# A change to a kernel

A Trainium2 kernel in raw Bass for eight cores. Each change is traced through the code before it is run; then its result is given, and at the end why.

## The inputs

From the reference program:

~~~python
kernel_name = 'mk_sandwich_d1_jaxref_1024_8283ee'
def setup_inputs(seed: int = 0):
    np.random.seed(seed)
    _w = jnp.asarray
    def _L0_attn_setup():
        import jax, jax.numpy as jnp
        import numpy as np
        D_MODEL = 1024
        N_HEADS = 16
        HEAD_DIM = 64
        WINDOW = 512
        ROPE_BASE = 10000.0
        def _rope_tables(L, hd, dtype):
            inv_freq = 1.0 / ROPE_BASE ** (jnp.arange(0, hd, 2, dtype=jnp.float32) / hd)
            freqs = jnp.arange(L, dtype=jnp.float32)[:, None] * inv_freq[None, :]
            cos = jnp.repeat(jnp.cos(freqs), 2, axis=-1).astype(dtype)
            sin = jnp.repeat(jnp.sin(freqs), 2, axis=-1).astype(dtype)
            return (cos, sin)
        def _rotate_half(x):
            x1 = x[..., ::2]
            x2 = x[..., 1::2]
            return jnp.stack((-x2, x1), axis=-1).reshape(x.shape)
        key = jax.random.key(seed)
        k1, k2, k3 = jax.random.split(key, 3)
        x = jax.random.normal(k1, (1, 4096, D_MODEL), jnp.float32)
        w_qkv = jax.random.normal(k2, (D_MODEL, 3 * D_MODEL), jnp.float32) * 0.02
        w_out = jax.random.normal(k3, (D_MODEL, D_MODEL), jnp.float32) * 0.02
        return {'x': x, 'w_qkv': w_qkv, 'w_out': w_out}
    _L0_attn_in = _L0_attn_setup()
    def _L0_ffn_setup():
        import jax, jax.numpy as jnp
        import numpy as np
        DIM = 1024
        def _reference_tuple_inner(x, W_r, W_k, W_v, mu_r, mu_k):
            B, T, C = x.shape
            x_prev = jnp.concatenate([jnp.zeros((B, 1, C), x.dtype), x[:, :-1, :]], axis=1)
            xr = mu_r * x + (1.0 - mu_r) * x_prev
            xk = mu_k * x + (1.0 - mu_k) * x_prev
            r = jax.nn.sigmoid(jnp.einsum('btc,dc->btd', xr, W_r))
            k = jnp.einsum('btc,dc->btd', xk, W_k)
            k_act = jnp.square(jax.nn.relu(k))
            out = r * jnp.einsum('btc,dc->btd', k_act, W_v)
            new_state = x[:, -1, :]
            return (out, new_state)
        key = jax.random.key(seed)
        ks = jax.random.split(key, 6)
        B, T, C = (8, 2048, DIM)
        x = jax.random.normal(ks[0], (B, T, C), dtype=jnp.float32)
        s = 1.0 / np.sqrt(C)
        W_r = jax.random.uniform(ks[1], (C, C), jnp.float32, -s, s)
        W_k = jax.random.uniform(ks[2], (C, C), jnp.float32, -s, s)
        W_v = jax.random.uniform(ks[3], (C, C), jnp.float32, -s, s)
        mu_r = jax.random.uniform(ks[4], (C,), jnp.float32)
        mu_k = jax.random.uniform(ks[5], (C,), jnp.float32)
        return {'x': x, 'W_r': W_r, 'W_k': W_k, 'W_v': W_v, 'mu_r': mu_r, 'mu_k': mu_k}
    _L0_ffn_in = _L0_ffn_setup()
    _d = {
        "L0_attn_x": _L0_attn_in["x"],
        "L0_attn_w_qkv": _L0_attn_in["w_qkv"],
        "L0_attn_w_out": _L0_attn_in["w_out"],
        "L0_ffn_W_r": _L0_ffn_in["W_r"],
        "L0_ffn_W_k": _L0_ffn_in["W_k"],
        "L0_ffn_W_v": _L0_ffn_in["W_v"],
        "L0_ffn_mu_r": _L0_ffn_in["mu_r"],
        "L0_ffn_mu_k": _L0_ffn_in["mu_k"],
    }
    _x0 = _d["L0_attn_x"]
    _d["L0_attn_x"] = jax.random.normal(jax.random.fold_in(jax.random.key(seed), 1), (4, 4096, 1024), dtype=_x0.dtype)
    del _x0
    return _d
~~~

## The kernel

This version passes the check below. Parts that the changes do not touch are left out, as marked.

~~~python
import numpy as np
import ml_dtypes
import concourse.bass as bass
import concourse.mybir as mybir
from concourse.bass_utils import run_bass_kernel_spmd
from contextlib import ExitStack
F32 = mybir.dt.float32
BF16 = mybir.dt.bfloat16
AF = mybir.ActivationFunctionType
ALU = mybir.AluOpType
AX = mybir.AxisListType
bfloat16 = ml_dtypes.bfloat16
D = 1024
NH = 16
HD = 64
EXT = 2560
NT = 20
QT0 = 3
NQ = NT - QT0
OUT_T = 2048
MASKV = -1e30
EPS = 1e-5
R = 6
XR = 5
RV = 6
PR = 4
TS = 16
LATE = 18
SEMS = (
# ... lines 30 to 37 left out
MM_SLOT = {"x": -2, "k0": 1, "k1": 2, "q0": 3, "kt": 5, "q1": 6, "v0": 8, "qt": 9, "v1": 11, "ot": 40,
           "w0": 44, "w1": 47}
STEP_SLOT = {"xload": -17, "tabload": -21, "stats1": -8, "rstd1": -7, "norm1": -6, "stats2a": 46,
             "stats2b": 48, "rstd2": 48, "nb2": 49, "apply2": 51, "add2": 52, "spill": 54}
HEAD_SLOT = {
# ... lines 43 to 51 left out
        "k0": 41, "k1": 42, "kt": 56, "q0": 45, "q1": 46, "qt": 58},
}
KG = 27
QG = 37
V0_SLOT = {"0": 59, "1": 60, "2": 62, "3": 64}
S_OFF = 12
EX_LAG = 2
PT_LAG = 3
AV_LAG = 9
OEV_LAG = 10
FK0 = 316
FK0_STEP = 2
FR0 = 334
F1 = 349
UNITS = [("fk", 0), ("fk", 1), ("fk", 2), ("fk", 3), ("fk", 4), ("fk", 5), ("fk", 6), ("fk", 7), ("fr", 0), ("fr", 1),
         ("fr", 2), ("fr", 3), ("fv", 0), ("fv", 1), ("fr", 4), ("fr", 5), ("fv", 2), ("fv", 3), ("fr", 6),
         ("fr", 7), ("fv", 4), ("fv", 5), ("fv", 6), ("fv", 7)]
EARLY_SLOT = {"stats3": 54, "rstd3": 56, "norm3": 58, "tx": 60}
MASK_OFF = 7
ITEM0 = {1: 320, 2: 345, 3: 369}
ITEM_STEP = {1: 3, 2: 2, 3: 3}
ITEM_SLOT = {"ld": -6, "stats3": -1, "rstd3": -1, "norm3": 1, "tx": 3}
MIX_START = {1: 337, 2: 358, 3: 382}
MIX_STEP = {1: 3, 2: 3, 3: 3}
DIF0 = 182
DIF_STEP = 16
POOL_STEP = 3
DIF_LEAD = 3
RMIX_LAG = 3
SMIX_LAG = 1
OUT_LAG = {"ff": 2, "rstd4": 2, "nb4": 3, "t2": 3, "ob": 5, "store": 12, "res": 0}
WF_SLOT = {"wfk": 305, "wfr": 316, "wfv": 327}
WF_STEP = 2
CAST0 = 80
CAST_STEP = 8
FULL_SLOT = 334
SPLIT = 640
HEAD_END = 59
N_FIRST = -30
def slot_table():
    table = {}
    for t in range(NT):
        steps = {} if t < QT0 else {w: TS * t + off for w, off in {**MM_SLOT, **STEP_SLOT}.items()}
        steps.update(HEAD_SLOT.get(t, {}))
        if t < 3:
            steps.update({"k0": KG + t, "k1": KG + t})
        elif t == 3:
            steps.update({"q0": QG, "q1": QG})
        if t == 0:
            steps.update({"v0": V0_SLOT["3"], "v1": V0_SLOT["3"]})
        for what, n in steps.items():
            assert (what, n) not in table
            table[(what, n)] = t
    for t in range(4, 8):
        table[("mask", TS * t + MASK_OFF)] = t
    for i in range(5):
        for what, off in EARLY_SLOT.items():
            table[(what, TS * (QT0 + i) + off)] = i
    for i in range(5, 17):
        sup, o = divmod(i - 1, 4)
        for what, off in ITEM_SLOT.items():
            table[(what, ITEM0[sup] + ITEM_STEP[sup] * o + off)] = i
    for c in range(8):
        for sup in range(1, 4):
            n = MIX_START[sup] + MIX_STEP[sup] * c // 2
            table[("mix", n)] = 8 * sup + c
            table[("dif", n - DIF_LEAD)] = 8 * sup + c
            table[("rmix", n + RMIX_LAG)] = 8 * sup + c
            table[("smix", n + SMIX_LAG)] = 8 * sup + c
        table[("dif", DIF0 + DIF_STEP * c)] = c
        for step in range(4):
            table[("pmix", DIF0 + DIF_STEP * c + POOL_STEP * (step + 1))] = 4 * c + step
    for sup in range(4):
        for i, (kind, j) in enumerate(UNITS):
            if sup > 0:
                n = F1 + 24 * (sup - 1) + i
            else:
                n = FK0 + FK0_STEP * i if i < 8 else FR0 + i - 8
            table[(kind, n)] = 8 * sup + j
            if kind == "fv":
                table[("ff", n + OUT_LAG["ff"])] = 8 * sup + j
                if j % 2 == 1:
                    for what in ("rstd4", "nb4", "t2", "ob", "store", "res"):
                        table[(what, n + OUT_LAG[what])] = 4 * sup + j // 2
    for what, n in WF_SLOT.items():
        for c in range(4):
            table[(what, n + WF_STEP * c)] = c
    for c in range(4):
        table[("vc", V0_SLOT[str(c)])] = c
    for i in range(24):
        table[("cast", CAST0 + CAST_STEP * i)] = i
    return table
AT = slot_table()
N_LAST = max(max(n for what, n in AT), TS * (NT - 1) + S_OFF + 15 + max(AV_LAG, OEV_LAG)) + 1
def tile_at(n, what):
    return AT.get((what, n))
HEAD_USES = {}
MM_ORDER = ("x", "k0", "k1", "q0", "kt", "q1", "vc", "v0", "qt", "v1", "ot", "w0", "w1", "tx", "fk", "fr", "fv")
def mm_units():
    table, uses, open_uses, count = {}, {}, {}, 0
    HEAD_USES.clear()
    for n in range(N_FIRST, N_LAST):
        for kind in MM_ORDER:
            t = tile_at(n, kind)
            if t is not None:
# ... lines 157 to 164 left out
                    table[(kind, t)] = (len(table), bank, open_uses[bank])
                    continue
                if n < HEAD_END:
                    bank = (6, 7, 0, 1, 2, 3, 4, 5)[count % (6 if open_uses else 8)]
                    HEAD_USES[bank] = uses.get(bank, 0) + 1
                elif n < FULL_SLOT:
                    bank = 6 + count % 2
                else:
                    bank = (6, 7, 0, 1, 2, 3)[count % 6]
                table[(kind, t)] = (len(table), bank, uses.get(bank, 0))
                uses[bank] = uses.get(bank, 0) + 1
                count += 1
    return table
MMI = mm_units()
def rope_units():
    table = {}
    for n in range(N_FIRST, N_LAST):
        for i, kind in enumerate(("k0", "k1", "q0", "q1")):
            t = tile_at(n, kind)
            if t is not None:
                table[(t, i)] = len(table)
    return table
ROPE = rope_units()
def mm_no(kind, t):
    return MMI[(kind, t)][0] + 1
def pair_no(t, p):
    return (t - QT0) * 8 + p
def head_at(n, lag):
    t, h = divmod(n - lag - S_OFF, TS)
    return (t, h) if QT0 <= t < NT else None
def head_no(t, h):
    return (t - QT0) * 16 + h
def group_no(t, g):
    return (t - QT0) * 2 + g
def rope_no(t, i):
    return ROPE[(t, i)]
def build_nc():
    nc = bass.Bass("TRN2", target_bir_lowering=False)
    d_x = nc.dram_tensor("x_ext", [EXT, D], F32, kind="ExternalInput").ap()
    d_wqkv = nc.dram_tensor("wqkv", [D, 3 * D], F32, kind="ExternalInput").ap()
    d_wout = nc.dram_tensor("wout", [D, D], F32, kind="ExternalInput").ap()
    d_wr = nc.dram_tensor("wr", [D, D], F32, kind="ExternalInput").ap()
    d_wk = nc.dram_tensor("wk", [D, D], F32, kind="ExternalInput").ap()
    d_wv = nc.dram_tensor("wv", [D, D], F32, kind="ExternalInput").ap()
    d_tabs = nc.dram_tensor("tabs", [128, EXT], F32, kind="ExternalInput").ap()
    d_mus = nc.dram_tensor("mus", [128, 16], F32, kind="ExternalInput").ap()
    d_consts = nc.dram_tensor("consts", [128, 8], F32, kind="ExternalInput").ap()
    d_ident = nc.dram_tensor("ident", [128, 128], BF16, kind="ExternalInput").ap()
    d_mq = nc.dram_tensor("mq", [128, 5 * 640], BF16, kind="ExternalInput").ap()
    d_out = nc.dram_tensor("out", [OUT_T, D], F32, kind="ExternalOutput").ap()
    d_wff = nc.dram_tensor("wff", [3, D, D], BF16, kind="Internal").ap()
    d_spill = nc.dram_tensor("x2spill", [NQ * 128, D], F32, kind="Internal").ap()
    es = ExitStack()
    S = {n: es.enter_context(nc.semaphore(n)) for n in SEMS}
# ... lines 219 to 225 left out
    with es:
        consts = es.enter_context(nc.sbuf_tensor("sb_consts", [128, 8], F32))
        mus = es.enter_context(nc.sbuf_tensor("sb_mus", [128, 16], F32))
        ident = es.enter_context(nc.sbuf_tensor("sb_ident", [128, 128], BF16))
        wbig = es.enter_context(nc.sbuf_tensor("wbig", [128, 24 * 1024], BF16))
        CE = consts[:, 2:3]
        CH = consts[:, 3:4]
        def wslice(base, c, lo, n):
            return wbig[:, base * 8192 + c * 1024 + lo:base * 8192 + c * 1024 + lo + n]
        with ExitStack() as p1:
            def sb(name, shape, dt):
                return p1.enter_context(nc.sbuf_tensor(name, shape, dt))
# ... lines 238 to 251 left out
            PT = sb("PT", [128, PR * 1280], BF16)
            onat = sb("onat", [128, 1024], BF16)
# ... lines 254 to 257 left out
            rs = sb("rs", [128, 32], F32)
            rl = sb("rl", [128, 16], F32)
# ... lines 260 to 263 left out
            PS = p1.enter_context(nc.psum_tensor("PS", [128, 4096], F32))
# ... lines 265 to 285 left out
            def mm_col(kind, t):
                return MMI[(kind, t)][1] * 512
            def empty_sem(kind, t):
                return S["free%d" % MMI[(kind, t)][1]]
            def empty_cnt(kind, t):
                return MMI[(kind, t)][2] + 1
            def wait_bank(pe, kind, t):
                bank, uses = MMI[(kind, t)][1:]
                if uses > 0:
                    pe.wait_ge(S["free%d" % bank], uses)
                if bank < 4 and uses == HEAD_USES.get(bank, 0):
                    pe.wait_ge(S["mx"], NQ * 16)
            def wait_head(pe, bank):
                if HEAD_USES.get(bank, 0) > 0:
                    pe.wait_ge(S["free%d" % bank], HEAD_USES[bank])
            def xsem(t):
                return S[("x0", "x1", "x2r", "x3", "x4")[t % XR]]
            def ptsem(pr):
                return S["pt%d" % (pr % PR)]
            def tabsem(t):
                return S["tab%d" % (t % 4)]
            def spsem(t):
                return S["spA"] if t % 2 == 0 else S["spB"]
            def odd_even_cnt(t, first):
                return 16 * ((t - first) // 2 + 1)
            def x_tile(t):
                return xb[:, (t % XR) * 1024:(t % XR) * 1024 + 1024]
            def xlt_part(t, lo, n):
                if t < 2:
                    return t1h[:, t * 1024 + lo:t * 1024 + lo + n]
                if t < 4:
                    return (onat if t == 2 else oTs)[:, lo:lo + n]
                return xlt[:, (t % 2) * 1024 + lo:(t % 2) * 1024 + lo + n]
            def stat(tab, t, k, n):
                return tab[:, (t % 2) * 16 + k:(t % 2) * 16 + k + n]
            def s_pieces(t, base):
                pieces = []
                for kb in range(5):
                    if t == QT0 and kb == 0:
                        continue
                    col = base + kb * 128
                    slot = (t - 4 + kb) % R
                    if pieces:
                        kb0, col0, n0 = pieces[-1]
                        if col0 // 512 == col // 512 and (t - 4 + kb0) % R + n0 == slot:
                            pieces[-1] = (kb0, col0, n0 + 1)
                            continue
                    pieces.append((kb, col, 1))
                return pieces
            def x2_tile(i):
                if i < 5:
                    return x_tile(i + QT0)
                if i < 9:
                    home = (tmpAB, tmpAB, xb, xb)[i - 5]
                    j = (i - 5) % 2
                else:
                    j = (i - 9) % 3 - 1
                    home = xb if j < 0 else tmpAB
                    j = 2 if j < 0 else j
                return home[:, j * 1024:(j + 1) * 1024]
            def xl2_part(i, lo, n):
                if i < 5:
                    return xl2a[:, lo:lo + n]
                return kqnat[:, (i % 2) * 1024 + lo:(i % 2) * 1024 + lo + n]
            def res_tile(g):
                return (kTf if g % 6 < 3 else vf)[:, (g % 3) * 1024:(g % 3) * 1024 + 1024]
            def stat2(tab, i, k, n):
                return tab[:, (i % 2) * 16 + k:(i % 2) * 16 + k + n]
            def spilled(eng, i):
                eng.wait_ge(spsem(i + QT0), odd_even_cnt(i + QT0, QT0))
# ... lines 356 to 412 left out
                    i = tile_at(n, "ld")
# ... lines 414 to 427 left out
                    g = tile_at(n, "res")
# ... lines 429 to 438 left out
                    g = tile_at(n, "store")
# ... lines 440 to 453 left out
            def transposes(pe, kind, t, src, base):
                col = 2 * mm_col(kind, t)
                for c in range(8):
                    last = pe.transpose(PSb[:, col + c * 128:col + (c + 1) * 128],
                                        src[:, base + c * 128:base + (c + 1) * 128], ident[:])
                last.then_inc(S["mm"], 1)
            def product(pe, kind, t, base, lo):
                col = mm_col(kind, t)
                for c in range(8):
                    last = pe.matmul(PSf[:, col:col + 512], xlt_part(t, c * 128, 128),
                                     wslice(base, c, lo, 512), start=(c == 0), stop=(c == 7))
                last.then_inc(S["mm"], 1)
            def inputs(pe, t):
                wait_bank(pe, "x", t)
                pe.wait_ge(S["xln"], t + 1)
                transposes(pe, "x", t, xln, (t % 2) * 1024)
            def partial(pe, kind, t, base, lo, cc):
                col = mm_col(kind, t)
                for c in (2 * cc, 2 * cc + 1):
                    last = pe.matmul(PSf[:, col:col + 512], xlt_part(t, c * 128, 128),
                                     wslice(base, c, lo, 512), start=(c == 0), stop=(c == 7))
                if cc == 3:
                    last.then_inc(S["mm"], 1)
            def head_keys(pe):
                for cc in range(4):
                    pe.wait_ge(S["wk%d" % cc], 16)
                    for t in range(3):
                        if cc == 0:
                            wait_bank(pe, "k0", t)
                            wait_bank(pe, "k1", t)
                            pe.wait_ge(empty_sem("x", t), empty_cnt("x", t))
                        partial(pe, "k0", t, 1, 0, cc)
                        partial(pe, "k1", t, 1, 512, cc)
                    if cc == 1:
                        inputs(pe, 3)
            def head_queries(pe):
                for cc in range(4):
                    pe.wait_ge(S["wq%d" % cc], 16)
                    if cc == 0:
                        wait_bank(pe, "q0", QT0)
                        wait_bank(pe, "q1", QT0)
                    partial(pe, "q0", QT0, 0, 0, cc)
                    partial(pe, "q1", QT0, 0, 512, cc)
            def head_values(pe, cc):
                pe.wait_ge(S["wv%d" % cc], 16)
                if cc == 0:
                    wait_bank(pe, "v0", 0)
                    wait_bank(pe, "v1", 0)
                partial(pe, "v0", 0, 2, 0, cc)
                partial(pe, "v1", 0, 2, 512, cc)
            def scores(pe, t, h):
                no = head_no(t, h)
                if h == 0:
                    pe.wait_ge(empty_sem("kt", t), empty_cnt("kt", t))
                    pe.wait_ge(empty_sem("qt", t), empty_cnt("qt", t))
                if no >= 2:
                    pe.wait_ge(S["mx"], no - 1)
                p, odd = divmod(h, 2)
                if no < 2:
                    wait_head(pe, 2 * odd)
                    wait_head(pe, 2 * odd + 1)
                qq = qO if odd else qE
                qc = (t % 2) * 1024 + p * 128
                for kb, col, nb in s_pieces(t, odd * 1024):
                    kc = (p * R + (t - 4 + kb) % R) * 128
                    last = pe.matmul(PSf[:, col:col + nb * 128], qq[:, qc:qc + 128],
                                     kT[:, kc:kc + nb * 128], start=True, stop=True)
                last.then_inc(S["sc"], 1)
            def weighted(pe, t, p):
                pr = pair_no(t, p)
                g = p // 4
                first_kb = 1 if t == QT0 else 0
                pe.wait_ge(ptsem(pr), 16 * (pr // PR + 1))
                if p == 0:
                    pe.wait_ge(empty_sem("v1", t), empty_cnt("v1", t))
                if p % 4 == 0 and group_no(t, g) < 2:
                    wait_head(pe, 4 + g)
                if p % 4 == 0 and group_no(t, g) >= 2:
                    pe.wait_ge(S["oev"], group_no(t, g) - 1)
                for odd in range(2):
                    h = 2 * p + odd
                    col = 2048 + g * 512 + (h % 8) * 64
                    for kb in range(first_kb, 5):
                        pc = (pr % PR) * 1280 + (odd * 5 + kb) * 128
                        vc = ((t - 4 + kb) % RV) * 1024 + h * 64
                        last = pe.matmul(PSf[:, col:col + 64], PT[:, pc:pc + 128], v_nat[:, vc:vc + 64],
                                         start=(kb == first_kb), stop=(kb == 4))
                last.then_inc(S["av"], 1)
            def tensor_program(pe):
                pe.wait_ge(S["setup"], 48)
                for n in range(N_FIRST, N_LAST):
# ... lines 545 to 589 left out
                    t = tile_at(n, "v1")
                    if t is not None and t > 0:
                        wait_bank(pe, "v1", t)
                        product(pe, "v1", t, 2, 512)
                    t = tile_at(n, "ot")
                    if t is not None:
                        wait_bank(pe, "ot", t)
                        pe.wait_ge(S["oev"], group_no(t, 1) + 1)
                        transposes(pe, "ot", t, onat, 0)
                    for h, kind in enumerate(("w0", "w1")):
                        t = tile_at(n, kind)
                        if t is not None:
                            if t == QT0:
                                pe.wait_ge(S["wo"], 64)
                            wait_bank(pe, kind, t)
                            pe.wait_ge(empty_sem("ot", t), empty_cnt("ot", t))
                            col = mm_col(kind, t)
                            for c in range(8):
                                last = pe.matmul(PSf[:, col:col + 512], oTs[:, c * 128:(c + 1) * 128],
                                                 wout_b[:, c * 1024 + h * 512:c * 1024 + h * 512 + 512],
                                                 start=(c == 0), stop=(c == 7))
                            last.then_inc(S["mm"], 1)
                    at = head_at(n, 0)
                    if at is not None:
                        scores(pe, *at)
                    at = head_at(n, AV_LAG)
                    if at is not None and at[1] % 2 == 1:
                        weighted(pe, at[0], at[1] // 2)
                    i = tile_at(n, "tx")
                    if i is not None:
                        wait_bank(pe, "tx", i)
                        pe.wait_ge(S["xl2"], i + 1)
                        col = 2 * mm_col("tx", i)
                        for c in range(8):
                            last = pe.transpose(PSb[:, col + c * 128:col + (c + 1) * 128], xl2_part(i, c * 128, 128),
                                                ident[:])
                        last.then_inc(S["mm"], 1)
                    u = tile_at(n, "fk")
                    if u is not None:
                        sup, j = divmod(u, 8)
                        if u == 0:
                            pe.wait_ge(S["wfk"], 64)
                        if u == 0:
                            pe.wait_ge(S["mix0"], 32)
# ... lines 634 to 637 left out
                        for c in range(8):
                            last = pe.matmul(PSf[:, col:col + 512], wslice(1, c, j * 128, 128),
                                             xk_home[sup][:, c * 512:c * 512 + 512], start=(c == 0), stop=(c == 7))
                        last.then_inc(S["mm"], 1)
                    u = tile_at(n, "fr")
                    if u is not None:
                        sup, j = divmod(u, 8)
                        o, h = divmod(j, 2)
                        if u == 0:
                            pe.wait_ge(S["wfr"], 64)
                        elif j == 0:
                            pe.wait_ge(S["mixr"], 8 * sup)
# ... lines 650 to 657 left out
                    if u is not None:
# ... lines 659 to 666 left out
                        for c in range(8):
                            last = pe.matmul(PSf[:, col:col + 512], kaT[:, c * 512 + o * 128:c * 512 + o * 128 + 128],
                                             wslice(2, c, h * 512, 512), start=(c == 0), stop=(c == 7))
                        last.then_inc(S["mm"], 1)
            def rope(ve, kind, t, i):
                no = rope_no(t, i)
# ... lines 673 to 675 left out
                if no >= 2:
                    ve.wait_ge(S["nat"], no - 1)
                ve.wait_ge(S["mm"], mm_no(kind, t))
                ve.tensor_tensor(bass.AP(tmpAB, toff, [[2048, 128], [64, 8], [32, 2], [1, 32]]),
                                 bass.AP(PS, base, [[4096, 128], [64, 8], [32, 2], [1, 32]]),
                                 bass.AP(tabs, tb, [[512, 128], [0, 8], [0, 2], [1, 32]]), ALU.mult)
                ve.tensor_tensor(bass.AP(tmpAB, 1024 + toff, [[2048, 128], [64, 8], [32, 2], [1, 32]]),
                                 bass.AP(PS, base + 32, [[4096, 128], [64, 8], [-32, 2], [1, 32]]),
                                 bass.AP(tabs, tb + 64, [[512, 128], [0, 8], [32, 2], [1, 32]]),
                                 ALU.mult).then_inc(empty_sem(kind, t), 1)
            def row_max(ve, t, h):
                no = head_no(t, h)
                lo = 128 if t == QT0 else 0
                mcol = (1 + t % 2 if 4 <= t <= 7 else 0) * 640
                ve.wait_ge(S["sc"], no + 1)
                if no == 0:
                    ve.wait_ge(S["masks"], 16)
                if 4 <= t <= 7 and h == 0:
                    ve.wait_ge(S["mask%d" % (t % 2)], 16 * (t // 2 - 1))
                if no >= 4:
                    ve.wait_ge(S["ex"], no - 3)
                col = (h % 2) * 1024
                dst = (no % 4) * 640
                ve.tensor_tensor_reduce(out=sneg[:, dst + lo:dst + 640], in0=PSf[:, col + lo:col + 640],
                                        in1=mqs[:, mcol + lo:mcol + 640], scale=-0.125, scalar=3e38,
                                        op0=ALU.add, op1=ALU.min,
                                        accum_out=nm[:, (t % 2) * 16 + h:(t % 2) * 16 + h + 1]).then_inc(S["mx"], 1)
            def stats3(ve, i):
                if i < 5:
                    ve.wait_ge(S["x2"], i + 1)
                else:
                    ve.wait_ge(S["ld%d" % ((i - 5) % 5)], 16 * ((i - 5) // 5 + 1))
                if i >= 7:
                    ve.wait_ge(S["nb3"], i - 6)
                ve.bn_stats(stat2(st3, i, 0, 6), x2_tile(i)[:, 0:512])
                ve.bn_stats(stat2(st3, i, 6, 6), x2_tile(i)[:, 512:1024])
                ve.drain()
                ve.bn_aggr(stat2(st3, i, 12, 2), stat2(st3, i, 0, 12)).then_inc(S["mv3"], 1)
            def norm3(ve, i):
                ve.wait_ge(S["rstd3"], i + 1)
                if i >= 1:
                    ve.wait_ge(S["mm"], mm_no("tx", i - 1))
                ve.tensor_scalar(xl2_part(i, 0, 1024), x2_tile(i), stat2(st3, i, 12, 1),
                                 stat2(st3, i, 14, 1), ALU.subtract, ALU.mult).then_inc(S["xl2"], 1)
            def mix_chunk(ve, u):
                sup, c = divmod(u, 8)
                cur = x2_home[sup]
                if c == 0:
                    ve.wait_ge(empty_sem("tx", 4 + 4 * sup), empty_cnt("tx", 4 + 4 * sup))
                    if sup == 1:
                        ve.wait_ge(S["av"], NQ * 8)
                        for pr in range(NQ * 8 - PR, NQ * 8):
                            ve.wait_ge(ptsem(pr), 16 * (pr // PR + 1))
                    if sup >= 2:
                        ve.wait_ge(S["mm"], mm_no("fr", (sup - 2) * 8 + 7))
                d = xr_half[sup % 2][:, c * 512:(c + 1) * 512]
                xp = bass.AP(x2T, cur + c * 520 + 7, [[8320, 128], [1, 512]])
# ... lines 733 to 735 left out
            def mix_receptance(gp, u):
                sup, c = divmod(u, 8)
                d = xr_half[sup % 2][:, c * 512:(c + 1) * 512]
                xp = bass.AP(x2T, x2_home[sup] + c * 520 + 7, [[8320, 128], [1, 512]])
                gp.wait_ge(S["mud"], u - 7)
                gp.wait_ge(S["mix"], u - 7)
                gp.tensor_tensor(d, mixfs[u % 2][:, 0:512], xp, ALU.add).then_inc(S["mixr"], 1)
            def scaled_difference(sc, u):
                sup, c = divmod(u, 8)
                if u == 8:
                    sc.wait_ge(S["mix0"], 32)
                    sc.wait_ge(empty_sem("q1", NT - 1), empty_cnt("q1", NT - 1))
                sc.wait_ge(S["dif"], u + 1)
                if u >= 10:
                    sc.wait_ge(S["mixr"], u - 9)
                sc.activation(mixfs[u % 2][:, 0:512], xr_half[sup % 2][:, c * 512:(c + 1) * 512], AF.Copy,
                              scale=mus[:, c:c + 1]).then_inc(S["mud"], 1)
# ... lines 753 to 756 left out
                    gp.wait_ge(empty_sem("tx", 4 + 4 * sup), empty_cnt("tx", 4 + 4 * sup))
# ... lines 758 to 768 left out
            def pool_mix(gp, v):
# ... lines 770 to 785 left out
                else:
                    gp.tensor_tensor(d, mixf[:], xp, ALU.add).then_inc(S["mix0"], 1)
                    if c == 7:
                        gp.wait_ge(S["mix0"], 32)
                        gp.tensor_copy(bass.AP(x2T, 7, [[8320, 128], [520, 8], [1, 1]]),
                                       bass.AP(x2T, 519, [[8320, 128], [520, 8], [1, 1]])).then_inc(S["mix0"], 1)
            def outputs(eng, g):
                lo = SPLIT if g == 15 else 0
                fo = (g % 2) * 1024
                eng.wait_ge(S["t2"], g + 1)
                eng.wait_ge(S["res%d" % (g % 6)], 16 * (g // 6 + 1))
                eng.tensor_tensor(res_tile(g)[:, lo:1024], res_tile(g)[:, lo:1024], ffb[:, fo + lo:fo + 1024],
                                  ALU.add).then_inc(S["ob" if g < 15 else "obl"], 1)
            def ff_out(ve, u):
                g, h = divmod(u, 2)
                col = mm_col("fv", u)
                ve.wait_ge(S["mm"], mm_no("fv", u))
                ve.wait_ge(empty_sem("fr", u), empty_cnt("fr", u))
                if u == 0:
                    ve.wait_ge(S["ex"], NQ * 16)
                if h == 0 and g >= 2:
                    ve.wait_ge(S["ob"], g - 1)
                fo = (g % 2) * 1024 + h * 512
                ve.tensor_tensor(ffb[:, fo:fo + 512], PSf[:, col:col + 512],
                                 rb[:, (u % 4) * 512:(u % 4) * 512 + 512], ALU.mult).then_inc(empty_sem("fv", u), 1)
                ve.drain()
                ve.bn_stats(stat2(st4, g, 6 * h, 6), ffb[:, fo:fo + 512])
                if h == 1:
                    ve.drain()
                    ve.bn_aggr(stat2(st4, g, 12, 2), stat2(st4, g, 0, 12)).then_inc(S["mv4"], 1)
            def vector_program(ve):
                for n in range(N_FIRST, N_LAST):
                    if n == 0:
                        ve.memset(qE[64:128, :], 0.0)
                        ve.memset(qO[0:64, :], 0.0).then_inc(S["consts_on"], 1)
                    at = head_at(n, 0)
                    if at is not None:
                        row_max(ve, *at)
                    at = head_at(n, OEV_LAG)
                    if at is not None and at[1] % 8 == 7:
                        t, h = at
                        g = h // 8
                        ve.wait_ge(S["av"], pair_no(t, h // 2) + 1)
                        ve.reciprocal(rl[:, g * 8:g * 8 + 8], rs[:, (t % 2) * 16 + 8 * g:(t % 2) * 16 + 8 * g + 8])
                        ve.drain()
                        if g == 0:
                            ve.wait_ge(S["mm"], mm_no("ot", t - 1) if t > QT0 else mm_no("v1", 2))
                        ve.tensor_tensor(bass.AP(onat, g * 512, [[1024, 128], [64, 8], [1, 64]]),
                                         bass.AP(PS, 2048 + g * 512, [[4096, 128], [64, 8], [1, 64]]),
                                         bass.AP(rl, g * 8, [[16, 128], [1, 8], [0, 64]]),
                                         ALU.mult).then_inc(S["oev"], 1)
                    for i, kind in ((0, "k0"), (1, "k1"), (2, "q0"), (3, "q1")):
                        t = tile_at(n, kind)
                        if t is not None:
                            if i == 0:
                                ve.wait_ge(tabsem(t), 16 * (t // 4 + 1))
                            rope(ve, kind, t, i)
# ... lines 843 to 850 left out
                    if t is not None:
                        ve.wait_ge(S["rstd1"], t + 1)
                        if t >= 2:
                            ve.wait_ge(S["mm"], mm_no("x", t - 2))
                        ve.tensor_scalar(xln[:, (t % 2) * 1024:(t % 2) * 1024 + 1024], x_tile(t), stat(st1, t, 12, 1),
                                         stat(st1, t, 14, 1), ALU.subtract, ALU.mult).then_inc(S["xln"], 1)
                    t = tile_at(n, "stats2a")
                    if t is not None:
# ... lines 859 to 866 left out
                    i = tile_at(n, "norm3")
                    if i is not None and i < 5:
                        norm3(ve, i)
                    i = tile_at(n, "stats3")
                    if i is not None:
                        stats3(ve, i)
                    u = tile_at(n, "ff")
                    if u is not None:
                        ff_out(ve, u)
                    g = tile_at(n, "nb4")
                    if g == 15:
                        ve.wait_ge(S["rstd4"], g + 1)
                        ve.scalar_tensor_tensor(stat2(st4, g, 15, 1), stat2(st4, g, 12, 1), -1.0, stat2(st4, g, 14, 1),
                                                ALU.mult, ALU.mult).then_inc(S["nbv"], 1)
                        left = ffb[:, (g % 2) * 1024:(g % 2) * 1024 + SPLIT]
                        ve.tensor_scalar(left, left, stat2(st4, g, 12, 1), stat2(st4, g, 14, 1),
# ... lines 883 to 887 left out
                    g = tile_at(n, "ob")
# ... lines 889 to 893 left out
            def rstd_of(sc, tab, t, done):
                sc.activation(stat(tab, t, 14, 1), stat(tab, t, 13, 1), AF.Ln, bias=CE, scale=1.0)
                sc.drain()
                sc.activation(stat(tab, t, 14, 1), stat(tab, t, 14, 1), AF.Exp, bias=0.0, scale=CH).then_inc(S[done], 1)
            def exps(sc, t, h):
                no = head_no(t, h)
                pr = no // 2
                lo = 128 if t == QT0 else 0
                sc.wait_ge(S["mx"], no + 1)
                if no == 0:
                    sc.wait_ge(S["pzero"], 1)
                if h % 2 == 0 and pr >= PR:
                    sc.wait_ge(ptsem(pr), 16 * (pr // PR))
                if h == 0 and t >= QT0 + 2:
                    sc.wait_ge(S["oev"], group_no(t - 2, 1) + 1)
                src = (no % 4) * 640
                dst = (pr % PR) * 1280 + (h % 2) * 640
                hc = (t % 2) * 16 + h
                sc.activation(Pn[:, dst + lo:dst + 640], sneg[:, src + lo:src + 640], AF.Exp,
                              bias=nm[:, hc:hc + 1], scale=-1.0, accum_out=rs[:, hc:hc + 1]).then_inc(S["ex"], 1)
            def x2T_out(sc, i):
                col = 2 * mm_col("tx", i)
                sc.wait_ge(S["mm"], mm_no("tx", i))
                src = PSb[:, col:col + 1024].rearrange("p (c f) -> p c f", c=8)
                if i == 0:
                    dst = bass.AP(x2T, 7, [[8320, 128], [520, 8], [1, 1]])
                    src = src[:, :, 127:128]
                else:
# ... lines 922 to 924 left out
                    if o == 0 and sup == 2:
                        sc.wait_ge(S["mm"], mm_no("fk", 7))
                    if o == 0 and sup == 3:
                        sc.wait_ge(S["mixr"], 8)
                        sc.wait_ge(S["dif"], 17)
                    dst = bass.AP(x2T, x2_home[sup] + 8 + o * 128, [[8320, 128], [520, 8], [1, 128]])
                sc.activation(dst, src, AF.Copy).then_inc(empty_sem("tx", i), 1)
            def kact_out(sc, u):
                sup, j = divmod(u, 8)
                col = mm_col("fk", u)
                sc.wait_ge(S["mm"], mm_no("fk", u))
                sc.activation(PSf[:, col:col + 512], PSf[:, col:col + 512], AF.Relu).then_inc(S["relu"], 1)
                sc.wait_ge(S["relu"], u + 1)
                if sup > 0 and j == 0:
                    sc.wait_ge(S["mm"], mm_no("fv", sup * 8 - 1))
                sc.activation(kaT[:, j * 512:(j + 1) * 512], PSf[:, col:col + 512],
                              AF.Square).then_inc(empty_sem("fk", u), 1)
            def sig_out(sc, u):
                col = mm_col("fr", u)
                r = rb[:, (u % 4) * 512:(u % 4) * 512 + 512]
                sc.wait_ge(S["mm"], mm_no("fr", u))
                if u == 0:
                    sc.wait_ge(S["mx"], NQ * 16)
                if u >= 4:
                    sc.wait_ge(empty_sem("fv", u - 4), empty_cnt("fv", u - 4))
                sc.activation(r, PSf[:, col:col + 512], AF.Sigmoid).then_inc(empty_sem("fr", u), 1)
# ... lines 951 to 987 left out
                    t = tile_at(n, "ot")
# ... lines 989 to 991 left out
                        sc.activation(oTs[:], PSb[:, col:col + 1024], AF.Copy).then_inc(empty_sem("ot", t), 1)
# ... lines 993 to 1010 left out
                    i = tile_at(n, "tx")
                    if i is not None:
                        x2T_out(sc, i)
                    i = tile_at(n, "norm3")
# ... lines 1015 to 1027 left out
                    i = tile_at(n, "rstd3")
# ... lines 1029 to 1036 left out
                    g = tile_at(n, "t2")
# ... lines 1038 to 1046 left out
            def rstd_pool(gp, tab, done):
                gp.tensor_scalar(tab[:, 14:15], tab[:, 13:14], EPS, 1.0, ALU.add, ALU.mult)
                gp.drain()
                gp.tensor_tensor(tab[:, 14:15], tab[:, 14:15], CH, ALU.pow).then_inc(S[done], 1)
                gp.drain()
            def scaled_mean(gp, tab, done):
                gp.tensor_scalar(tab[:, 15:16], tab[:, 12:13], tab[:, 14:15], -1.0, ALU.mult, ALU.mult).then_inc(
                    S[done], 1)
            def weight_load(gp, dst, src, sem, chunks=True):
                for c in range(4):
                    gp.dma_start(out=dst[:, 2 * c:2 * c + 2, :], in_=src[:, 2 * c:2 * c + 2, :]).then_inc(
                        S[sem + str(c) if chunks else sem], 16)
# ... lines 1059 to 1091 left out
                    i = tile_at(n, "rstd3")
# ... lines 1093 to 1116 left out
                    g = tile_at(n, "nb4")
# ... lines 1118 to 1124 left out
                    g = tile_at(n, "ob")
# ... lines 1126 to 1159 left out
def _consts_for(half):
    consts = np.zeros((128, 8), np.float32)
    consts[:, 2] = EPS
    consts[:, 3] = -0.5
    return consts
def _tabs_for(pos):
    p = np.maximum(pos, 0).astype(np.float64)
    inv_freq = 1.0 / 10000.0 ** (np.arange(0, HD, 2, dtype=np.float64) / HD)
    fr = p[:, None] * inv_freq[None, :]
    cos = np.cos(fr)
    sin = np.sin(fr)
    t = np.zeros((EXT, 128), np.float32)
    t[:, 0:32] = cos
    t[:, 32:64] = cos
    t[:, 64:96] = -sin
    t[:, 96:128] = sin
    return t
def _tabs_sbufmajor(t):
    out = np.zeros((128, EXT), np.float32)
    for j in range(NT):
        out[:, j * 128:(j + 1) * 128] = t[j * 128:(j + 1) * 128, :]
    return out
def _mq_for(half):
    ii = np.arange(128)
    first = np.where(ii[None, :] >= ii[:, None] + 1, 0.0, MASKV).astype(np.float32)
    diag = np.where(ii[None, :] <= ii[:, None], 0.0, MASKV).astype(np.float32)
    out = np.zeros((128, 5, 640), np.float32)
    out[:, :, 0:128] = first[:, None, :]
    out[:, :, 512:640] = diag[:, None, :]
    if half == 0:
        for q in range(4):
            out[:, q, 0:(4 - q) * 128] = MASKV
    return out.reshape(128, 5 * 640).astype(bfloat16)
# ... lines 1193 to 1205 left out
    for core in range(8):
# ... lines 1207 to 1221 left out
    res = run_bass_kernel_spmd(nc, in_maps, core_ids=list(range(8)))
    out = np.zeros((4, 4096, D), np.float32)
    for core in range(8):
# ... lines 1225 to 1228 left out
~~~

## The check

Each version is built for the chip and then run in the instruction-level simulator with its race detector on. The run must end, and the outputs must be finite and agree with the reference within bounds. A version can fail by a data race, a semaphore race, a deadlock, NaN or inf, wrong values, a read of memory that it has not written, or a refusal by the build. The simulator fills memory that was never written with NaN and refuses most reads of bytes that still belong to an earlier tile.

## Change 1, to the kernel above

~~~diff
--- before.py
+++ after.py
@@ -55,10 +55,10 @@
 QG = 37
 V0_SLOT = {"0": 59, "1": 60, "2": 62, "3": 64}
 S_OFF = 12
+MX_LAG = 0
 EX_LAG = 2
 PT_LAG = 3
 AV_LAG = 9
-OEV_LAG = 10
 FK0 = 316
 FK0_STEP = 2
 FR0 = 334
@@ -85,6 +85,8 @@
 CAST0 = 80
 CAST_STEP = 8
 FULL_SLOT = 334
+ALL_SLOT = 346
+V_END = 66
 SPLIT = 640
 HEAD_END = 59
 N_FIRST = -30
@@ -142,7 +144,7 @@
         table[("cast", CAST0 + CAST_STEP * i)] = i
     return table
 AT = slot_table()
-N_LAST = max(max(n for what, n in AT), TS * (NT - 1) + S_OFF + 15 + max(AV_LAG, OEV_LAG)) + 1
+N_LAST = max(max(n for what, n in AT), TS * (NT - 1) + S_OFF + 15 + AV_LAG + 1 + MX_LAG) + 1
 def tile_at(n, what):
     return AT.get((what, n))
 HEAD_USES = {}
@@ -168,9 +170,9 @@
                     bank = (6, 7, 0, 1, 2, 3, 4, 5)[count % (6 if open_uses else 8)]
                     HEAD_USES[bank] = uses.get(bank, 0) + 1
                 elif n < FULL_SLOT:
-                    bank = 6 + count % 2
+                    bank = 6 + count % 2 if n < V_END else 4 + count % 4
                 else:
-                    bank = (6, 7, 0, 1, 2, 3)[count % 6]
+                    bank = (6, 7, 4, 5, 0, 2)[count % 6] if n < ALL_SLOT else (6, 7, 4, 5, 0, 2, 1, 3)[count % 8]
                 table[(kind, t)] = (len(table), bank, uses.get(bank, 0))
                 uses[bank] = uses.get(bank, 0) + 1
                 count += 1
@@ -194,8 +196,24 @@
     return (t, h) if QT0 <= t < NT else None
 def head_no(t, h):
     return (t - QT0) * 16 + h
-def group_no(t, g):
-    return (t - QT0) * 2 + g
+def score_col(no):
+    return no % 2 * 1024
+def weighted_no(t, p):
+    return 2 * pair_no(t, p) + 1 + AV_LAG + p % 2
+def weighted_col(t, p):
+    return score_col(weighted_no(t, p)) + 640 + p // 2 % 2 * 128
+def evict_no(t, p):
+    return (t - QT0) * 4 + (2, 3, 6, 7).index(p)
+def pair_at(n, lag):
+    no = n - S_OFF - lag - TS * QT0
+    for odd in range(2):
+        t, h = divmod(no - AV_LAG - odd, 16)
+        if 0 <= t < NQ and h % 4 == 1 + 2 * odd:
+            return QT0 + t, h // 2
+    return None
+def evict_at(no):
+    at = pair_at(no + S_OFF + TS * QT0, 0)
+    return evict_no(*at) if at is not None and at[1] in (2, 3, 6, 7) else None
 def rope_no(t, i):
     return ROPE[(t, i)]
 def build_nc():
@@ -295,9 +313,20 @@
                     pe.wait_ge(S["free%d" % bank], uses)
                 if bank < 4 and uses == HEAD_USES.get(bank, 0):
                     pe.wait_ge(S["mx"], NQ * 16)
+                    if bank % 2 == 1:
+                        pe.wait_ge(S["oev"], NQ * 4)
             def wait_head(pe, bank):
                 if HEAD_USES.get(bank, 0) > 0:
                     pe.wait_ge(S["free%d" % bank], HEAD_USES[bank])
+            def wait_scores_read(pe, no):
+                if no < 2:
+                    wait_head(pe, 2 * no)
+                    wait_head(pe, 2 * no + 1)
+                else:
+                    pe.wait_ge(S["mx"], min(no - 1, NQ * 16))
+                    e = evict_at(no - 2)
+                    if e is not None:
+                        pe.wait_ge(S["oev"], e + 1)
             def xsem(t):
                 return S[("x0", "x1", "x2r", "x3", "x4")[t % XR]]
             def ptsem(pr):
@@ -506,33 +535,25 @@
                 if h == 0:
                     pe.wait_ge(empty_sem("kt", t), empty_cnt("kt", t))
                     pe.wait_ge(empty_sem("qt", t), empty_cnt("qt", t))
-                if no >= 2:
-                    pe.wait_ge(S["mx"], no - 1)
+                wait_scores_read(pe, no)
                 p, odd = divmod(h, 2)
-                if no < 2:
-                    wait_head(pe, 2 * odd)
-                    wait_head(pe, 2 * odd + 1)
                 qq = qO if odd else qE
                 qc = (t % 2) * 1024 + p * 128
-                for kb, col, nb in s_pieces(t, odd * 1024):
+                for kb, col, nb in s_pieces(t, score_col(no)):
                     kc = (p * R + (t - 4 + kb) % R) * 128
                     last = pe.matmul(PSf[:, col:col + nb * 128], qq[:, qc:qc + 128],
                                      kT[:, kc:kc + nb * 128], start=True, stop=True)
                 last.then_inc(S["sc"], 1)
             def weighted(pe, t, p):
                 pr = pair_no(t, p)
-                g = p // 4
                 first_kb = 1 if t == QT0 else 0
                 pe.wait_ge(ptsem(pr), 16 * (pr // PR + 1))
                 if p == 0:
                     pe.wait_ge(empty_sem("v1", t), empty_cnt("v1", t))
-                if p % 4 == 0 and group_no(t, g) < 2:
-                    wait_head(pe, 4 + g)
-                if p % 4 == 0 and group_no(t, g) >= 2:
-                    pe.wait_ge(S["oev"], group_no(t, g) - 1)
+                wait_scores_read(pe, weighted_no(t, p))
                 for odd in range(2):
                     h = 2 * p + odd
-                    col = 2048 + g * 512 + (h % 8) * 64
+                    col = weighted_col(t, p) + odd * 64
                     for kb in range(first_kb, 5):
                         pc = (pr % PR) * 1280 + (odd * 5 + kb) * 128
                         vc = ((t - 4 + kb) % RV) * 1024 + h * 64
@@ -594,7 +615,7 @@
                     t = tile_at(n, "ot")
                     if t is not None:
                         wait_bank(pe, "ot", t)
-                        pe.wait_ge(S["oev"], group_no(t, 1) + 1)
+                        pe.wait_ge(S["oev"], evict_no(t, 7) + 1)
                         transposes(pe, "ot", t, onat, 0)
                     for h, kind in enumerate(("w0", "w1")):
                         t = tile_at(n, kind)
@@ -609,12 +630,12 @@
                                                  wout_b[:, c * 1024 + h * 512:c * 1024 + h * 512 + 512],
                                                  start=(c == 0), stop=(c == 7))
                             last.then_inc(S["mm"], 1)
+                    at = pair_at(n, 0)
+                    if at is not None:
+                        weighted(pe, *at)
                     at = head_at(n, 0)
                     if at is not None:
                         scores(pe, *at)
-                    at = head_at(n, AV_LAG)
-                    if at is not None and at[1] % 2 == 1:
-                        weighted(pe, at[0], at[1] // 2)
                     i = tile_at(n, "tx")
                     if i is not None:
                         wait_bank(pe, "tx", i)
@@ -694,12 +715,26 @@
                     ve.wait_ge(S["mask%d" % (t % 2)], 16 * (t // 2 - 1))
                 if no >= 4:
                     ve.wait_ge(S["ex"], no - 3)
-                col = (h % 2) * 1024
+                col = score_col(no)
                 dst = (no % 4) * 640
                 ve.tensor_tensor_reduce(out=sneg[:, dst + lo:dst + 640], in0=PSf[:, col + lo:col + 640],
                                         in1=mqs[:, mcol + lo:mcol + 640], scale=-0.125, scalar=3e38,
                                         op0=ALU.add, op1=ALU.min,
                                         accum_out=nm[:, (t % 2) * 16 + h:(t % 2) * 16 + h + 1]).then_inc(S["mx"], 1)
+            def attended(ve, t, p):
+                pr = pair_no(t, p)
+                g = p // 4
+                ve.wait_ge(S["av"], pr + 1)
+                if p % 4 == 2:
+                    ve.wait_ge(S["ex"], head_no(t, 8 * g + 7) + 1)
+                    ve.reciprocal(rl[:, 8 * g:8 * g + 8], rs[:, (t % 2) * 16 + 8 * g:(t % 2) * 16 + 8 * g + 8])
+                    ve.drain()
+                    if g == 0:
+                        ve.wait_ge(S["mm"], mm_no("ot", t - 1) if t > QT0 else mm_no("v1", 2))
+                ve.tensor_tensor(bass.AP(onat, (p - 2) * 128, [[1024, 128], [256, 2], [64, 2], [1, 64]]),
+                                 bass.AP(PS, weighted_col(t, p - 2), [[4096, 128], [128, 2], [64, 2], [1, 64]]),
+                                 bass.AP(rl, (p - 2) * 2, [[16, 128], [4, 2], [1, 2], [0, 64]]),
+                                 ALU.mult).then_inc(S["oev"], 1)
             def stats3(ve, i):
                 if i < 5:
                     ve.wait_ge(S["x2"], i + 1)
@@ -818,22 +853,12 @@
                     if n == 0:
                         ve.memset(qE[64:128, :], 0.0)
                         ve.memset(qO[0:64, :], 0.0).then_inc(S["consts_on"], 1)
-                    at = head_at(n, 0)
+                    at = head_at(n, MX_LAG)
                     if at is not None:
                         row_max(ve, *at)
-                    at = head_at(n, OEV_LAG)
-                    if at is not None and at[1] % 8 == 7:
-                        t, h = at
-                        g = h // 8
-                        ve.wait_ge(S["av"], pair_no(t, h // 2) + 1)
-                        ve.reciprocal(rl[:, g * 8:g * 8 + 8], rs[:, (t % 2) * 16 + 8 * g:(t % 2) * 16 + 8 * g + 8])
-                        ve.drain()
-                        if g == 0:
-                            ve.wait_ge(S["mm"], mm_no("ot", t - 1) if t > QT0 else mm_no("v1", 2))
-                        ve.tensor_tensor(bass.AP(onat, g * 512, [[1024, 128], [64, 8], [1, 64]]),
-                                         bass.AP(PS, 2048 + g * 512, [[4096, 128], [64, 8], [1, 64]]),
-                                         bass.AP(rl, g * 8, [[16, 128], [1, 8], [0, 64]]),
-                                         ALU.mult).then_inc(S["oev"], 1)
+                    at = pair_at(n, MX_LAG)
+                    if at is not None and at[1] in (2, 3, 6, 7):
+                        attended(ve, *at)
                     for i, kind in ((0, "k0"), (1, "k1"), (2, "q0"), (3, "q1")):
                         t = tile_at(n, kind)
                         if t is not None:
@@ -905,7 +930,7 @@
                 if h % 2 == 0 and pr >= PR:
                     sc.wait_ge(ptsem(pr), 16 * (pr // PR))
                 if h == 0 and t >= QT0 + 2:
-                    sc.wait_ge(S["oev"], group_no(t - 2, 1) + 1)
+                    sc.wait_ge(S["oev"], evict_no(t - 2, 7) + 1)
                 src = (no % 4) * 640
                 dst = (pr % PR) * 1280 + (h % 2) * 640
                 hc = (t % 2) * 16 + h
~~~

### Trace

1. Hunks in order.
 - Constants: `MX_LAG = 0` is added, `OEV_LAG` dropped, `ALL_SLOT = 346` and `V_END = 66` added; `N_LAST` is rewritten.
 - `mm_units`: slots 66 to 333 rotate over banks 4 to 7, slots 334 to 345 over 6,7,4,5,0,2, later slots over all eight.
 - Helpers: `score_col`, `weighted_no`, `weighted_col`, `evict_no`, `pair_at`, `evict_at` replace `group_no`.
 - `wait_bank`: odd banks below 4 also wait `oev` at `NQ * 4`. `wait_scores_read` is new (`free*`, `mx`, `oev`).
 - `scores` and `weighted`: both use `wait_scores_read`; weighted output moves from banks 4 and 5 to banks 1 and 3.
 - `ot`: new `oev` count. In the tensor loop `weighted` now precedes `scores`.
 - `row_max`: `score_col`. `attended` replaces the old eviction, at four per tile.
 - `exps`: new `oev` count.

2. Numbering. With `no = n - 60`, pair p of query tile τ = t - 3 has `weighted_no` = 2(8τ+p)+10+p%2. So p = 0..7 gives 16τ + 10, 13, 14, 17, 18, 21, 22, 25. `pair_at` gives the same: h=1 gives 1+9 = 10, h=3 gives 3+10 = 13. Even p is even-numbered, so columns 640 and up (bank 1); odd p goes to 1664 and up (bank 3). Evictions sit at 16τ + 14, 17, 22, 25, in the order that `evict_no` counts.

3. Do columns overlap with scores? Scores take 640 columns, that is bank 0 whole and bank 1 columns 0..127. Weighted takes 640..767 or 768..895, chosen by `p // 2 % 2`. Pairs 0 and 2 take different slots, and so do 1 and 3. The columns are disjoint.

4. Can a `start` in bank 1 break an open group? The Trainium skill (PSUM) says that `first_mm` clears written-bits over the whole bank but leaves the data. Each weighted head runs its kb chain to the end before the next head or score begins, and TensorE matmuls run in program order. No partial sum is open when another `start` lands.

5. Shapes in `attended`: onat from `(p - 2) * 128`, strides 256, 64, 1, takes pairs p-2 and p. PSUM from `weighted_col(t, p - 2)` with stride 128 takes slots 0 and 1. `rl` from `(p - 2) * 2` with stride 4 takes heads 2(p-2), +1, +4, +5. These agree. There is one PSUM input, which VectorE may take.

6. `rs` and `rl`: the reciprocal at p=2 takes heads 0..7 behind `ve.wait_ge(S["ex"], head_no(t, 8 * g + 7) + 1)`; p=6 takes heads 8..15. `exps` of tile t+2 waits `evict_no(t - 2, 7) + 1`, after both reciprocals. The onat overwrite waits on `ot` of t-1, or `v1` of tile 2 at first, before p=2.

7. First trips. Scores 0 and 1 wait the head uses of banks 0..3. Weighted 10 waits `mx` ≥ 9, so row_max 8 has left banks 0 and 1, and scores 10 follows with the same wait. The removed `wait_head(pe, 4 + g)` went with weighted's use of banks 4 and 5; the units now there wait `free4`/`free5` through `wait_bank`.

8. Does a deadlock arise from `oev`? Eviction 16τ+25 falls at n = 16τ+85; `ot` at TS*(τ+3)+40 = 16τ+88 is later. The next p=2 eviction, at n = 16τ+90, needs that `ot`, which precedes it on TensorE. The chain advances.

9. Middle trip, bank reuse. After eviction 14 (bank 1), scores 16 waits `evict_at(14)`. After eviction 17 (bank 3), scores 19 waits `evict_at(17)`; weighted 21 comes after that score on the same queue and itself asks `mx` ≥ 20 and `evict_at(19)`, which is None. So protection of weighted 21 comes from scores 19 and also from its own `mx` wait, since row_max 19 follows attended 17 on VectorE.

10. Last trip, τ = 16: heads end at 271. Weighted numbers are 266, 269, 270, 273, 274, 277, 278, 281; evictions 270, 273, 278, 281. Scores 272 and 275 do not exist. Who then carries the wait for evictions 270 and 273?
 - Weighted 274 asks `min(273, 272)` = 272 on `mx` and `evict_at(272)` = None. Row_max 271 follows attended 270 on VectorE, a strict FIFO queue, and raises `mx` to 272, so that pair is covered through the FIFO.
 - Weighted 277 (p=5, bank 3, slot 0, columns 1664..1791) asks `mx` ≥ 272 and `evict_at(275)` = None. Attended 273 (p=3) reads exactly 1664..1919 in bank 3. It issues after row_max 271, so `mx` = 272 says nothing about it. No `oev` wait stands there.

11. Does anything else between n = 333 and n = 337 order TensorE behind attended 273? `ptsem` for p=5 concerns heads 266 and 267, already past row_max. `ot` of tile 19 waits `oev` only at n = 344. Slots between hold weighted 274, `fr` 0..2 (334 to 336) and `w1` of tile 18 (335). `fr` runs in banks 6,7,4,5,0,2; the printed `wait_bank` asks `oev` only for banks 1 and 3, which nothing else takes before slot 346. Earlier users of banks 4 to 7 include fk, tx and ot, drained by ScalarE, whose printed waits name no `oev`, and w0/w1; `fr` 0 takes bank 2, used before by a head unit and the scores, and asks `mx` ≥ 272; tile 18's own `apply2` is at 339. `fr` 0 waits `wfr`. Lines 650 to 657 and the VectorE handling of w0/w1 are left out; the printed slots show no VectorE release after 333 needed this early.

12. Weighted 281 (p=7, bank 3, slot 1) asks `evict_at(279)` = None, so it repeats the gap: it overwrites columns attended 273 reads, without its own wait. Weighted 278 in bank 1 follows eviction 270, already covered.

13. Could the gap be closed by data flow? Attended 273 waits `av` from weighted 273, which orders it after TensorE's write but not before the next. The Trainium skill (PSUM) says a TensorE write and a VectorE read of one bank and quadrant at once is a collision; here the very columns also coincide.

14. Other places: `wait_bank` at slot 346 and later asks `oev` ≥ 68 = NQ*4 for banks 1 and 3; the last eviction is at n = 341, so it can be met. `min(no - 1, NQ * 16)` avoids waiting past 272.

15. Forecast: the only fault found is the tail of the last tile, where weighted p=5 overwrites bank 3 with no wait on attended p=3. Values may well come out right, since three units separate them in time, but the accesses are unordered, so a data race report is expected. The remaining doubt is an unseen wait that orders them transitively.

Verdict before the run: it fails with a data race (chance of passing: 14 in 100).

### Result

The version failed with a data race.

~~~text
PsumBankConflict: PSUM bank conflict (core 0): PE WRITE(PS) and the earlier DVE READ(PS) both use PSUM bank 3, partitions 0-31, and nothing orders them: the earlier instruction is DVE instruction #950 and engine PE is only synchronized with DVE instructions through #949.
Prior Instruction I-8280 : DVE TensorTensor out=[dt.bfloat16@onat_set+128:[[1024, 128], [256, 2], [1, 128]]] in=[dt.float32@PS_set+1664:[[4096, 128], [1, 256]], dt.float32@rl_set+2:[[16, 128], [4, 2], [1, 2], [0, 64]]] op=AluOpType.mult  update:S[oev]++1
Current Instruction I-5664 :  PE Matmult out=[dt.float32@PS_set+1664:[[4096, 128], [1, 64]]] in=[dt.bfloat16@v_nat_set+3712:[[6144, 128], [1, 64]], dt.bfloat16@PT_set+1280:[[5120, 128], [1, 128]]] start_tensor_calc=True stop_tensor_calc=False tile_size=(128, 128) tile_position=(0, 0) 
~~~

## Trying a fix

Steps 10 and 11 found this. `onat_set+128` and `rl_set+2` mark attended p=3. `PS_set+1664`, `v_nat_set+3712` (head 10) and `PT_set+1280` fit weighted p=5 of tile 19. That matmul needs its own `oev` wait for p=3, which also covers p=7 through queue order.

~~~diff
--- before.py
+++ after.py
@@ -552,4 +552,6 @@
                     pe.wait_ge(empty_sem("v1", t), empty_cnt("v1", t))
                 wait_scores_read(pe, weighted_no(t, p))
+                if p == 5:
+                    pe.wait_ge(S["oev"], evict_no(t, 3) + 1)
                 for odd in range(2):
                     h = 2 * p + odd
~~~

For tile 19 the count is 66, reached by attended p=3 at slot 333, while weighted p=5 stands at slot 337, so no cycle appears. In earlier tiles scores 16τ+19 already wait for the same count, so nothing new is required there. Weighted p=7 follows on the same queue, and bank 1 is covered by `mx` at 272. The remaining risk is a second fault in left-out lines, such as the handling of units now placed in banks 4 and 5. Chance of passing: 88 in 100.

The patched version passed the check.

The run confirms that the added wait orders pair 5 behind the eviction of pair 3, and that the units now in banks 4 and 5 raise no second fault; the patched version was not run on a chip. The patch cures the fault. In tiles before 19 the wait repeats one that `scores` has already made. It keeps the whole change, and the printed code shows no other place to mend.

## Why change 1 failed

The rule is in the message: two engines on one PSUM bank and quadrant need an order. The kernel before change 1 had `pe.wait_ge(S["oev"], group_no(t, g) - 1)` on each reuse of a group. After it, `wait_scores_read` asks `oev` for an eviction only at the access numbered two later; for eviction 273 that would be scores 275, which does not exist.

On a chip the unordered pair could do harm: the Trainium skill (PSUM) says a TensorE write against a VectorE read in one bank and quadrant raises a collision and mostly gives the reader wrong data. Whether they overlap in time is not run.

The trace in hindsight. The forecast was right, by the reported cause. Steps 10 and 11 decided it.

Step 15 is false in "three units separate them in time": step 11's own list between slots 333 and 337 holds five, weighted 274, `fr` 0 to 2 and `w1`.

Step 11 rested partly on left-out lines (`fr` waits, handling of `w0`/`w1`); the message settles that doubt, since PE was synchronized only through DVE #949, one short of #950. Its "whose printed waits name no `oev`" fits the printed lines of the drains it lists (lines 989 to 991, in the `ot` drain, are left out) but not ScalarE as a whole: `exps` waits on `oev`, though only for the evictions of tile t-2 (count 60 for tile 19), so that wait does not cover eviction 273.

The second gap, step 12's weighted 281, is covered in the patched version: its own lookup, `evict_at(279)`, still gives None, but weighted 277's new wait comes first on the same queue.

To carry over. When a buffer's reuse is guarded by a wait that an interleaved stream carries, run the last trip after that stream has ended, and check that each remaining writer is still ordered behind the last reader, by its own wait or by that of an earlier instruction on its queue.
